# A change to a kernel

A Trainium2 kernel in raw Bass. Each change is traced through the code before it is run; then its result is given, and at the end why.

## The inputs

The reference program's inputs, by name, type and shape:

~~~text
x: float32 [2, 1024, 256]
cond_1024: float32 [2, 256]
L0_cond_router_w: float32 [8, 256]
L0_cond_router_t_w: float32 [8, 256]
L0_cond_router_bias: float32 [8]
L0_cond_sw1: float32 [512, 256]
L0_cond_sw3: float32 [512, 256]
L0_cond_sw2: float32 [256, 512]
L0_cond_rw1: float32 [8, 128, 256]
L0_cond_rw2: float32 [8, 256, 128]
L0_attn_inproj_f: float32 [256, 1024]
L0_attn_conv_w_f: float32 [512, 4]
L0_attn_conv_b_f: float32 [512]
L0_attn_xproj_f: float32 [512, 48]
L0_attn_dt_w_f: float32 [16, 512]
L0_attn_dt_b_f: float32 [512]
L0_attn_Alog_f: float32 [512, 16]
L0_attn_Dp_f: float32 [512]
L0_attn_outproj_f: float32 [512, 256]
L0_attn_inproj_b: float32 [256, 1024]
L0_attn_conv_w_b: float32 [512, 4]
L0_attn_conv_b_b: float32 [512]
L0_attn_xproj_b: float32 [512, 48]
L0_attn_dt_w_b: float32 [16, 512]
L0_attn_dt_b_b: float32 [512]
L0_attn_Alog_b: float32 [512, 16]
L0_attn_Dp_b: float32 [512]
L0_attn_outproj_b: float32 [512, 256]
L0_attn_gate_w: float32 [512, 256]
L0_attn_gate_b: float32 [256]
L0_attn_proj_w: float32 [256, 256]
L0_attn_proj_b: float32 [256]
L0_ffn_phi: float32 [256, 64, 32]
L0_ffn_W: float32 [64, 256, 256]
L0_ffn_b: float32 [64, 256]
~~~

## The kernel

This version passes the check below. Parts that the changes do not touch are left out, as marked.

~~~python
# ... lines 1 to 3 stand in the diff
from concourse import mybir
F32 = mybir.dt.float32
F32R = mybir.dt.float32r
ALU = mybir.AluOpType
ACT = mybir.ActivationFunctionType
AX_X = mybir.AxisListType.X
P = 128
BATCH, SEQ, DM = 2, 1024, 256
TOKENS = BATCH * SEQ
CT = 512
KC = DM // P
SHARED, EXPERTS, EXPERT_H, TOP_K = 512, 8, 128, 2
SU = SHARED // P
UNITS = SU + EXPERTS
def split_products(nc, out, lhs, rhs, first, last):
    for i, (x, y) in enumerate(((0, 0), (0, 1), (1, 0))):
        mm = nc.tensor.matmul(out, lhs[x], rhs[y], start=first and i == 0, stop=last and i == 2)
    return mm
def wait(eng, semaphore, value):
    if isinstance(value, int) and value <= 0:
        return
    eng.wait_ge(semaphore, value)
def moe_phase(nc, a, cond, ahead):
    with ExitStack() as ctx:
# ... lines 28 to 31 left out
        def sem(name):
            return ctx.enter_context(nc.semaphore("moe_" + name))
        NT = TOKENS // P
        CB, NC = SEQ // CT, TOKENS // CT
# ... lines 36 to 93 left out
        def _(sp):
# ... lines 95 to 104 left out
            ahead.load_vectors(sp, a)
            ahead.load_weights(sp, a, 0)
            for c in range(NC):
                b, h = divmod(c, CB)
                if c == 2:
                    for cc in range(KC):
                        sp.wait_ge(stored[0][cc], 16)
                    ahead.load_tokens(sp, cond, 0)
                for cc in range(KC):
                    sp.wait_ge(second_read, KC * c + cc + 1)
                    sp.dma_start(cond[2 * b, :, cc, h * CT:(h + 1) * CT], out_sb[:, cc, :]
                                 ).then_inc(stored[0][cc], 16)
                    sp.wait_ge(turned_back, KC * c + cc + 1)
                    sp.dma_start(cond[2 * b + 1, :, cc, (CB - 1 - h) * CT:(CB - h) * CT], rev_sb[:, cc, :]
# ... lines 119 to 122 left out
        def _(pe):
# ... lines 124 to 138 left out
            def chunk(c, first_chunk=False):
                xs = [[x_s[i][:, k, bass.ds(c * CT, CT)] for i in range(2)] for k in range(KC)]
                def hidden(u):
# ... lines 142 to 158 left out
                    else:
                        for t in range(CT // P):
                            for i in range(2):
                                gates = comb_s[i][:, t, u - SU:u - SU + 1].to_broadcast([P, P])
                                mm = nc.tensor.matmul(factor[:, t * P:(t + 1) * P], gates, ident_s[:],
# ... lines 164 to 188 left out
        def _(act):
            def high(s):
# ... lines 191 to 196 left out
                nc.scalar.activation(part(s, 0), SPLITS[s][0], ACT.Copy).then_inc(high_done, 1)
# ... lines 198 to 200 left out
            nc.scalar.activation(ident_s[:], ident[:], ACT.Copy).then_inc(ident_done, 1)
            act.wait_ge(summed, 1)
            nc.scalar.activation(prob[:], score[:], ACT.Sigmoid).then_inc(probs_done, 1)
            def high_hidden(c, u):
# ... lines 205 to 209 left out
                nc.scalar.activation(hid_s[0][:, u % HB, :], hid[:, u % 2, :], ACT.Copy).then_inc(hid_high, 1)
            def chunk(c, first_chunk=False):
# ... lines 212 to 221 left out
                for cc in range(KC):
# ... lines 223 to 225 left out
                    nc.scalar.activation(out_sb[:, cc, :], second[:, cc, :], ACT.Copy,
# ... lines 227 to 237 left out
        def _(dve):
# ... lines 239 to 244 left out
            nc.vector.tensor_copy(temb_wide[:], temb[:].unsqueeze(3).to_broadcast([P, KC, BATCH, P])
# ... lines 246 to 250 left out
            for b in range(BATCH):
                step = nc.vector.tensor_tensor(score[:, b * TPB:(b + 1) * TPB, :], logits[:, b * TPB:(b + 1) * TPB, :],
                                               t_logit[:, b, :].unsqueeze(1).to_broadcast([P, TPB, EXPERTS]), ALU.add)
# ... lines 254 to 256 left out
            link(nc.vector.tensor_tensor(score[:], prob[:], bias[:].unsqueeze(1).to_broadcast([P, NT, EXPERTS]), ALU.add))
            other = score[:].unsqueeze(2).to_broadcast([P, NT, EXPERTS, EXPERTS])
            own = score[:].unsqueeze(3).to_broadcast([P, NT, EXPERTS, EXPERTS])
            link(nc.vector.tensor_tensor(gt[:], other, own, ALU.is_gt))
            link(nc.vector.tensor_tensor(eq[:], other, own, ALU.is_equal))
            link(nc.vector.tensor_tensor(eq[:], eq[:], tri[:].unsqueeze(1).to_broadcast([P, NT, EXPERTS, EXPERTS]), ALU.mult))
# ... lines 263 to 265 left out
            link(nc.vector.tensor_tensor(comb[:], prob[:], mask[:], ALU.mult))
            link(nc.vector.tensor_reduce(den[:], comb[:], AX_X, ALU.add))
            link(nc.vector.tensor_scalar(big[:], den[:], 1e-9, None, ALU.is_gt))
            link(nc.vector.tensor_scalar(half[:], big[:], -1.0 / TOP_K, 1.0 / TOP_K, ALU.mult, ALU.add))
            link(nc.vector.tensor_scalar(den[:], den[:], 1e-9, None, ALU.add))
            link(nc.vector.reciprocal(rden[:], den[:]))
            link(nc.vector.tensor_tensor(rden[:], rden[:], big[:], ALU.mult))
            link(nc.vector.tensor_tensor(comb[:], comb[:], rden[:].unsqueeze(2).to_broadcast([P, NT, EXPERTS]), ALU.mult))
            link(nc.vector.tensor_tensor(mask[:], mask[:], half[:].unsqueeze(2).to_broadcast([P, NT, EXPERTS]), ALU.mult))
            link(nc.vector.tensor_tensor(comb[:], comb[:], mask[:], ALU.add))
            def chunk(c):
# ... lines 277 to 286 left out
                for u in range(UNITS):
                    dve.wait_ge(first_done, 2 * (UNITS * c + u) + 2)
                    dve.wait_ge(act_done, UNITS * c + u + 1)
                    wait(dve, hid_split, UNITS * c + u - 1)
                    nc.vector.tensor_tensor(hid[:, u % 2, :], act_h[:, u % 2, :], first[:, u % 3, 1, :],
                                            ALU.mult).then_inc(hid_done, 1)
                    if u >= 1:
                        low_hidden(u - 1)
                low_hidden(UNITS - 1)
                for cc in range(KC):
                    dve.wait_ge(second_read, KC * c + cc + 1)
                    wait(dve, stored[1][cc], 16 * c)
                    nc.vector.tensor_copy(rev_sb[:, cc, :], out_sb[:, cc, ::-1]).then_inc(turned_back, 1)
            chunk(0)
            with dve.Fori(1, NC) as c:
                chunk(c)
DIN, NST, DTR, TAPS = 512, 16, 16, 4
DC = DIN // P
GROUPS = 2 * BATCH
HALVES = SEQ // CT
PASSES = 2
Q = DC // PASSES
RG = 4
# ... lines 310 to 316 stand in the diff
IN_AT = (4, 7, 8, 11)
OUT_AT = (13, 15)
X_AT, DT_AT = 19, (21, 23)
CONV_AT = (9, 11, 13, 15)
TANH_AT = (13, 16, 17, 19)
SCALE_AT = (18, 20)
SOFT_AT = (3, 5)
ROWS_AT, NEXT_SOFT_AT = 22, (25, 27)
ADD_TAP_AT = (11, 12, 14, 16)
STEP_AT, NEXT_STEP_AT = 11, 30
TAP_AT = (18, 23, 27, 30)
SILU_AT = (27, 31, 35, 37)
# ... lines 329 to 334 stand in the diff
    def step(k, p):
        return [use for q in range(Q) for use in ((0, ("dt", k, p, q)), (1, ("z", k, p, q)))]
    order = feed(0)
    for k in range(BLOCKS):
        order += step(k, 1)
        if k + 1 < BLOCKS:
            order += [(dc % 2, ("u", k + 1, dc)) for dc in range(DC)]
        if k > 0:
            order += [(cc, ("out", k - 1, cc)) for cc in range(KC)]
        if k + 1 < BLOCKS:
            order += [(0, ("x", k + 1))] + step(k + 1, 0)
    order += [(cc, ("out", BLOCKS - 1, cc)) for cc in range(KC)]
    uses, count = {}, [0, 0]
    for bank, use in order:
        count[bank] += 1
        uses[use] = count[bank]
    return uses
class GateLoads:
    def __init__(self, nc, ctx):
        self.weights = ctx.enter_context(nc.sbuf_tensor("gate_weights", [P, 2 * KC, DM], F32))
        self.bias = ctx.enter_context(nc.sbuf_tensor("gate_bias", [P, KC], F32))
        self.loaded = ctx.enter_context(nc.semaphore("gate_loaded"))
    def load(self, sp, a):
        for dst, name in ((self.weights, "gatew"), (self.bias, "gateb")):
            sp.dma_start(dst[:], a[name]).then_inc(self.loaded, 16)
class FirstLoads:
    def __init__(self, nc, ctx):
        def sb(name, shape):
            return ctx.enter_context(nc.sbuf_tensor("scan_" + name, shape, F32))
        self.inw = sb("inw", [P, KC, 2 * DIN])
        self.xw = sb("xw", [P, DC, DTR + 2 * NST])
        self.dtw = sb("dtw", [DTR, DIN])
        self.vec = sb("vec", [P, 2, DC, NST + TAPS + 3])
        self.xin = sb("xin", [P, KC, CT])
        self.vecs, self.weights, self.xin_in = (ctx.enter_context(nc.semaphore("scan_" + n)) for n in ("vecs", "weights", "xin_in"))
        self.inw_in = [ctx.enter_context(nc.semaphore(f"scan_inw_in{k}")) for k in range(2)]
    def load_weights(self, sp, a, g):
        for k in range(2):
            sp.dma_start(self.inw[:, :, k * DIN:(k + 1) * DIN], a["inw"][g % 2][:, :, k * DIN:(k + 1) * DIN]
                         ).then_inc(self.inw_in[k], 16)
        for dst, name in ((self.xw, "xw"), (self.dtw, "dtw")):
            sp.dma_start(dst[:], a[name][g % 2]).then_inc(self.weights, 16)
    def load_vectors(self, sp, a):
        sp.dma_start(self.vec[:], a["vecs"]).then_inc(self.vecs, 16)
# ... lines 379 to 385 stand in the diff
        def ps(name, shape):
            return ctx.enter_context(nc.psum_tensor("scan_" + name, shape, F32))
        def sem(name):
            return ctx.enter_context(nc.semaphore("scan_" + name))
        inw, xw, dtw, vec, xin = ahead.inw, ahead.xw, ahead.dtw, ahead.vec, ahead.xin
        outw = sb("outw", [P, DC, DM])
        ident = sb("ident", [P, P])
        diag = sb("diag", [P, 2, DC, P])
        neg_a, cw, cb, dtb, dp = (vec[:, :, :, lo:hi] for lo, hi in (
            (0, NST), (NST, NST + TAPS), *((NST + TAPS + j, NST + TAPS + j + 1) for j in range(3))))
        u = sb("u", [P, DC, TAPS - 1 + SEQ])
        uc = sb("uc", [P, UCR, DC, CT])
        first_tap = sb("first_tap", [P, CT])
        th = sb("th", [P, 2, CT])
        thz = sb("thz", [P, Q, CT])
        dbl = sb("dbl", [DTR + 2 * NST, CT])
        delta, du, sz = (sb(n, [P, PASSES, Q, CT]) for n in ("delta", "du", "sz"))
        relu = sb("relu", [P, Q, CT])
        bc = sb("bc", [P, RG, 2, NR, CT])
        dbu = sb("dbu", [P, DBR, Q, CT])
        hc = sb("hc", [P, HCR, CT])
        carry = sb("carry", [P, DC, NST])
        yo = sb("yo", [P, KC, CT])
        ysum = ps("ysum", [P, Q, CT])
        hs = ps("hs", [P, HSR, CT])
        pb = ps("pb", [P, 2, CT])
        vecs, weights, xin_in, inw_in = ahead.vecs, ahead.weights, ahead.xin_in, ahead.inw_in
        outw_in, ident_in = sem("outw_in"), sem("ident_in")
        neg_done, zeroed, diag_done = sem("neg_done"), sem("zeroed"), sem("diag_done")
        bank_ready = [sem(f"bank_ready{i}") for i in range(2)]
        bank_free = [sem(f"bank_free{i}") for i in range(2)]
        u_done, tap_done, tap_added = sem("u_done"), sem("tap_done"), sem("tap_added")
        conv, uc_done, th_done, thz_done = sem("conv"), sem("uc_done"), sem("th_done"), sem("thz_done")
        bc_out = sem("bc_out")
        bc_in = [sem(f"bc_in{r}") for r in range(RG)]
# ... lines 421 to 426 stand in the diff
        USES = bank_uses()
        block = ctx.enter_context(nc.Block())
        def add_tap(engine, eng, k, dc):
            eng.wait_ge(tap_done, DC * k + dc + 1)
            engine.tensor_tensor(uc[:, k % UCR, dc, :], uc[:, k % UCR, dc, :], first_tap[:], ALU.add
                                 ).then_inc(tap_added, 1)
        def steps(engine, eng, k, p):
            w = PASSES * k + p
            for q in range(Q):
                eng.wait_ge(soft, 3 * Q * w + 2 * Q + q + 1)
                engine.tensor_tensor(delta[:, p, q, :], delta[:, p, q, :], relu[:, q, :], ALU.add
                                        ).then_inc(delta_done, 1)
            eng.wait_ge(uc_done, DC * (k + 1))
            for q in range(Q):
                eng.wait_ge(delta_done, Q * w + q + 1)
                engine.tensor_tensor(du[:, p, q, :], delta[:, p, q, :], uc[:, k % UCR, Q * p + q, :], ALU.mult
                                        ).then_inc(du_done, 1)
        @block.sync
        def _(sp):
            def load_outw(g):
                sp.dma_start(outw[:], a["outw"][g % 2]).then_inc(outw_in, 16)
            def rows(k):
                sp.wait_ge(bank_free[0], USES["x", k])
                sp.dma_start(bc_rows[k], dbl[DTR:DTR + 2 * NST, :]).then_inc(bc_out, 16)
# ... lines 451 to 457 stand in the diff
            def store(k):
                g, h = divmod(k, HALVES)
                for cc in range(KC):
                    sp.wait_ge(bank_free[cc], USES["out", k, cc])
                sp.dma_start(y_all[g][:, :, h * CT:(h + 1) * CT], yo[:]).then_inc(yo_stored, 16)
# ... lines 463 to 469 stand in the diff
                    for q in range(Q):
                        sp.wait_ge(bank_ready[0], USES["dt", k, 1, q])
                        sp.wait_ge(bank_ready[1], USES["z", k, 1, q])
                    if h == HALVES - 1:
                        ahead.load_weights(sp, a, g + 1)
                    ahead.load_tokens(sp, cond, k + 1)
                if k > 0:
                    store(k - 1)
                    if h == 0:
                        load_outw(g)
                if k + 1 < BLOCKS:
                    rows(k + 1)
            store(BLOCKS - 1)
            sp.wait_ge(yo_stored, 16 * BLOCKS)
        @block.tensor
        def _(pe):
            def claim(bank, *key):
                wait(pe, bank_free[bank], USES[key] - 1)
            def in_proj(k, dc):
                claim(dc % 2, "u", k, dc)
                if dc == 0:
                    pe.wait_ge(inw_in[0], 16 * (k // HALVES + 1))
# ... lines 492 to 496 left out
            def x_proj(k):
                pe.wait_ge(weights, 32 * (k // HALVES + 1))
                claim(0, "x", k)
                for dc in range(DC):
                    pe.wait_ge(uc_done, DC * k + dc + 1)
                    mm = nc.tensor.matmul(pb[0:DTR + 2 * NST, 0, :], xw[:, dc, :], uc[:, k % UCR, dc, :],
# ... lines 503 to 509 left out
            def z_gate(k, p, q):
                dc = Q * p + q
                claim(1, "z", k, p, q)
                if p == 0 and q == 0:
                    pe.wait_ge(inw_in[1], 16 * (k // HALVES + 1))
                for c in range(KC):
                    mm = nc.tensor.matmul(pb[:, 1, :], inw[:, c, DIN + dc * P:DIN + (dc + 1) * P], xin[:, c, :],
                                          start=(c == 0), stop=(c == KC - 1))
                mm.then_inc(bank_ready[1], 1)
            def dt_z(k, p, q):
                step_size(k, p, q)
                z_gate(k, p, q)
            def out_proj(k, cc, tiles=range(DC)):
                pe.wait_ge(yg_done, DC * k + tiles[-1] + 1)
                if k % HALVES == 0:
                    pe.wait_ge(outw_in, 16 * (k // HALVES + 1))
                claim(cc, "out", k, cc)
                for dc in tiles:
                    mm = nc.tensor.matmul(pb[:, cc, :], outw[:, dc, cc * P:(cc + 1) * P], uc[:, k % UCR, dc, :],
                                          start=(dc == 0), stop=(dc == DC - 1))
                if tiles[-1] == DC - 1:
                    mm.then_inc(bank_ready[cc], 1)
# ... lines 532 to 538 stand in the diff
                        nc.tensor.matmul(ysum[:, q, :], diag[:, k // HALVES % 2, Q * p + q, :], uc[:, k % UCR, Q * p + q, :],
                                         start=False, stop=False)
                    nc.tensor.matmul(ysum[:, q, :], ident[:], hc[:, s % HCR, :],
                                     start=(n == 0), stop=(n == NST - 1)).then_inc(ysum_done, 1)
            for dc in range(DC):
                in_proj(0, dc)
            x_proj(0)
            for q in range(Q):
                step_size(0, 0, q)
            for q in range(Q):
                z_gate(0, 0, q)
            pe.wait_ge(ident_in, 16)
            pe.wait_ge(diag_done, 2 * DC)
            for k in range(BLOCKS):
                for i in range(PASSES * NST):
                    if i in (0, 1):
                        dt_z(k, 1, i)
                    add_states(k, *divmod(i, NST))
                    if k + 1 < BLOCKS and i in IN_AT:
                        in_proj(k + 1, IN_AT.index(i))
                    if k > 0 and i in OUT_AT:
                        out_proj(k - 1, OUT_AT.index(i))
                    if k + 1 < BLOCKS and i == X_AT:
                        x_proj(k + 1)
                    if k + 1 < BLOCKS and i in DT_AT:
                        dt_z(k + 1, 0, DT_AT.index(i))
                    if k + 1 == BLOCKS and i in DT_AT:
                        out_proj(k, DT_AT.index(i), range(Q))
            for cc in range(KC):
                out_proj(BLOCKS - 1, cc, range(Q, DC))
        @block.scalar
        def _(act):
            def conv_in(k, dc):
                v = k // HALVES % 2
                bank = dc % 2
                act.wait_ge(bank_ready[bank], USES["u", k, dc])
                lo = TAPS - 1 + (k % HALVES) * CT
                nc.scalar.activation(u[:, dc, lo:lo + CT], pb[:, bank, :], ACT.Copy).then_inc(u_done, 1)
# ... lines 577 to 581 left out
                nc.scalar.activation(first_tap[:], u[:, dc, lo - TAPS + 1:lo - TAPS + 1 + CT], ACT.Copy,
# ... lines 583 to 587 left out
            def copy_rows(k):
                act.wait_ge(bank_ready[0], USES["x", k])
                wait(act, bc_out, 16 * k)
                nc.scalar.activation(dbl[:], pb[0:DTR + 2 * NST, 0, :], ACT.Copy).then_inc(bank_free[0], 1)
            def soft_in(k, p, q):
                dc = Q * p + q
                w = PASSES * k + p
                act.wait_ge(bank_ready[0], USES["dt", k, p, q])
                bias = dtb[:, k // HALVES % 2, dc]
                wait(act, delta_done, Q * (w - 1) + q + 1)
                wait(act, du_done, Q * (w - PASSES) + q + 1)
                nc.scalar.activation(delta[:, p, q, :], pb[:, 0, :], ACT.Abs, bias=bias).then_inc(soft, 1)
                nc.scalar.activation(relu[:, q, :], pb[:, 0, :], ACT.Relu, bias=bias).then_inc(bank_free[0], 1)
            def gate_tanh(k, p, q):
                act.wait_ge(bank_ready[1], USES["z", k, p, q])
                wait(act, bank_free[1], USES["z", k, p, q] - 1)
                nc.scalar.activation(thz[:, q, :], pb[:, 1, :], ACT.Tanh, scale=0.5).then_inc(thz_done, 1)
            def soft_exp(k, p, q):
                w = PASSES * k + p
                act.wait_ge(soft, 3 * Q * w + 2 * q + 1)
                nc.scalar.activation(delta[:, p, q, :], delta[:, p, q, :], ACT.Exp, scale=-1.0).then_inc(soft, 1)
            def soft_step(k, p, q):
                soft_in(k, p, q)
                gate_tanh(k, p, q)
                soft_exp(k, p, q)
            def soft_ln(k, p):
                w = PASSES * k + p
                for q in range(Q):
                    act.wait_ge(soft, 3 * Q * w + 2 * q + 2)
                    nc.scalar.activation(delta[:, p, q, :], delta[:, p, q, :], ACT.Ln, bias=1.0).then_inc(soft, 1)
            def keep(m):
# ... lines 619 to 629 stand in the diff
                if n == 0:
# ... lines 631 to 637 stand in the diff
                wait(act, yo_stored, 16 * k)
                act.wait_ge(bank_ready[cc], USES["out", k, cc])
                nc.scalar.activation(yo[:, cc, :], pb[:, cc, :], ACT.Copy, scale=0.5).then_inc(bank_free[cc], 1)
            act.wait_ge(vecs, 16)
            act.wait_ge(zeroed, 3)
            nc.scalar.activation(neg_a[:], neg_a[:], ACT.Exp).then_inc(neg_done, 1)
            for dc in range(DC):
                conv_in(0, dc)
                if dc >= 1:
                    conv_tanh(0, dc - 1)
            conv_tanh(0, DC - 1)
            copy_rows(0)
            for q in range(Q):
                soft_in(0, 0, q)
                soft_exp(0, 0, q)
            soft_ln(0, 0)
            act.wait_ge(neg_done, 2)
            for k in range(BLOCKS):
                for i in range(PASSES * NST):
                    decay(k, *divmod(i, NST))
                    if k == 0 and i < Q:
# ... lines 659 to 663 left out
                    if k + 1 < BLOCKS:
# ... lines 665 to 667 left out
                            conv_tanh(k + 1, TANH_AT.index(i))
                    if k > 0 and i in SCALE_AT:
                        scale_out(k - 1, SCALE_AT.index(i))
                    if k + 1 < BLOCKS:
                        if i == ROWS_AT:
                            copy_rows(k + 1)
                        if i in NEXT_SOFT_AT:
                            soft_step(k + 1, 0, NEXT_SOFT_AT.index(i))
                        if i == NEXT_SOFT_AT[-1] + 1:
                            soft_ln(k + 1, 0)
            for cc in range(KC):
                scale_out(BLOCKS - 1, cc)
        @block.gpsimd
        def _(pool):
            def inputs(k, p, n):
                m = PASSES * NST * k + p * NST + n
                if n == 0:
                    pool.wait_ge(du_done, Q * (PASSES * k + p + 1))
                if n % NR == 0 and p == 0:
                    pool.wait_ge(bc_in[n // NR], 16 * (k + 1))
# ... lines 688 to 702 stand in the diff
                if t == 1:
                    dve.wait_ge(tap_added, DC * k + dc + 1)
                else:
                    dve.wait_ge(conv, (TAPS - 2) * (DC * k + dc) + t - 1)
                lo = (k % HALVES) * CT + t
                nc.vector.scalar_tensor_tensor(uc[:, k % UCR, dc, :], u[:, dc, lo:lo + CT],
                                               cw[:, k // HALVES % 2, dc, t:t + 1], uc[:, k % UCR, dc, :],
                                               ALU.mult, ALU.add).then_inc(conv, 1)
            def silu(k, dc):
                dve.wait_ge(th_done, DC * k + dc + 1)
                nc.vector.scalar_tensor_tensor(uc[:, k % UCR, dc, :], th[:, dc % 2, :], 1.0, uc[:, k % UCR, dc, :],
                                               ALU.add, ALU.mult).then_inc(uc_done, 1)
            def gate_in(k, p, q):
                dve.wait_ge(thz_done, Q * (PASSES * k + p) + q + 1)
                wait(dve, yg_done, Q * (PASSES * (k - 1) + p) + q + 1)
                nc.vector.scalar_tensor_tensor(sz[:, p, q, :], thz[:, q, :], 1.0, pb[:, 1, :], ALU.add, ALU.mult
                                               ).then_inc(bank_free[1], 1)
            def gate_out(k, p, q):
                dc = Q * p + q
                dve.wait_ge(ysum_done, UB * k + (p + 1) * NST * Q - Q + q + 1)
                nc.vector.tensor_tensor(uc[:, k % UCR, dc, :], ysum[:, q, :], sz[:, p, q, :], ALU.mult
                                        ).then_inc(yg_done, 1)
            def scan(k, p, n):
                h = k % HALVES
                for q in range(Q):
                    dc = Q * p + q
                    m = PASSES * NST * k + p * NST + n
                    s = m * Q + q
                    dve.wait_ge(da_done, s + 1)
# ... lines 732 to 743 stand in the diff
                wait(dve, ysum_done, s - HCR + 1)
                nc.vector.tensor_tensor(hc[:, s % HCR, :], hs[:, s % HSR, :], bc[:, n // NR, 1, n % NR, :], ALU.mult
                                        ).then_inc(hc_done, 1)
            def between(k, j):
                if k + 1 < BLOCKS:
                    for dc in range(DC):
                        if j - TAP_AT[dc] in range(1, TAPS - 1):
                            tap(k + 1, dc, j - TAP_AT[dc])
                        if j == SILU_AT[dc]:
                            silu(k + 1, dc)
                    if j in NEXT_GATE_AT:
                        gate_in(k + 1, 0, NEXT_GATE_AT.index(j))
                if k == 0 and j in FIRST_GATE_AT:
                    gate_in(0, 0, FIRST_GATE_AT.index(j))
                if j in GATE_AT:
                    gate_in(k, 1, GATE_AT.index(j))
                if k > 0 and j in GATE_OUT_AT:
                    gate_out(k - 1, 1, GATE_OUT_AT.index(j))
                if j - 2 * NST in GATE_OUT_AT:
                    gate_out(k, 0, GATE_OUT_AT.index(j - 2 * NST))
            nc.vector.memset(u[:, :, 0:TAPS - 1], 0.0).then_inc(zeroed, 1)
            dve.wait_ge(vecs, 16)
            nc.vector.tensor_scalar(cw[:], cw[:], 0.5, None, ALU.mult).then_inc(zeroed, 1)
            nc.vector.tensor_scalar(cb[:], cb[:], 0.5, None, ALU.mult).then_inc(zeroed, 1)
            dve.wait_ge(neg_done, 1)
            dve.wait_ge(zeroed, 3)
            nc.vector.tensor_scalar(neg_a[:], neg_a[:], -1.0, None, ALU.mult).then_inc(neg_done, 1)
# ... lines 771 to 778 left out
            for d in range(2):
                for dc in range(DC):
                    nc.vector.tensor_scalar(diag[:, d, dc, :], ident[:], dp[:, d, dc], None, ALU.mult).then_inc(diag_done, 1)
            steps(nc.vector, dve, 0, 0)
            for k in range(BLOCKS):
                for i in range(PASSES * NST):
                    p, n = divmod(i, NST)
                    scan(k, p, n)
                    between(k, 2 * i)
                    for q in range(Q):
                        weigh(k, p, n, q)
                    between(k, 2 * i + 1)
            for q in range(Q):
                gate_out(BLOCKS - 1, 1, q)
# ... lines 793 to 813 left out
def mix_phase(nc, a, y_all, x1_rows, x1_stored, kept, gates):
    xt_s, xm_s = kept["xt_s"], kept["xm_s"]
    with ExitStack() as ctx:
# ... lines 817 to 820 left out
        def sem(name):
            return ctx.enter_context(nc.semaphore("mix_" + name))
        NC, CB = TOKENS // CT, SEQ // CT
        gw, gb, loaded_w = gates.weights, gates.bias, gates.loaded
# ... lines 825 to 849 left out
        def backward(t, k, c):
            b, h = divmod(c, CB)
            lo = b * SEQ + (CB - 1 - h) * CT
            return t[:, k, lo:lo + CT][:, ::-1]
        def piece_low(engine, eng, u):
            b, cc = divmod(u, KC)
# ... lines 856 to 858 left out
        def mix(engine, eng, c):
            for k in range(KC):
                eng.wait_ge(gate_done, KC * c + k + 1)
                eng.wait_ge(dif_done, KC * c + k + 1)
                engine.tensor_tensor(dif[:, c, k, :], dif[:, c, k, :], gate[:, c % 2, k, :], ALU.mult
                                        ).then_inc(mul_done, 1)
            for k in range(KC):
                eng.wait_ge(mul_done, KC * c + k + 1)
                if c >= 2:
                    eng.wait_ge(proj_mm, KC * (c - 1))
                engine.tensor_tensor(y[:, c % 2, k, :], dif[:, c, k, :], backward(yb, k, c), ALU.add
                                        ).then_inc(y_done, 1)
        TG = MT // 2
        block = ctx.enter_context(nc.Block())
        @block.sync
        def _(sp):
            for c in range(NC):
                b, h = divmod(c, CB)
                sp.dma_start(yf[:, :, c * CT:(c + 1) * CT], y_all[2 * b][:, :, h * CT:(h + 1) * CT]
                             ).then_inc(loaded_y[c], 16)
                hb = CB - 1 - h
# ... lines 880 to 885 stand in the diff
                    sp.dma_start(x1[:, :, b * SEQ:(b + 1) * SEQ], a["xT"][:, :, b * SEQ:(b + 1) * SEQ]
                                 ).then_inc(loaded_x[b], 16)
            sp.dma_start(kept["phi"][:], a["phi"][:, :, 0:CT]).then_inc(kept["loaded_phi"], 16)
            for b in range(BATCH):
                for j in range(TG):
                    sp.wait_ge(turn_read[j % 2], b * TG + j // 2 + 1)
                    sp.dma_start(x1_rows[:, b, 2 * j:2 * j + 2, :], turn_sb[:, j % 2, :].rearrange("p (m d) -> p m d", m=2)
                                 ).then_inc(x1_stored[j % 2], 16)
            for q in range(2):
                sp.wait_ge(x1_stored[q], 16 * BATCH * TG // 2)
        @block.tensor
        def _(pe):
            def gate_sums(c):
                pe.wait_ge(loaded_y[c], 2 * 16)
                if c >= 2:
                    pe.wait_ge(gate_done, KC * (c - 1))
                for cc in range(KC):
                    for k in range(2 * KC):
                        rhs = yf[:, k, c * CT:(c + 1) * CT] if k < KC else backward(yb, k - KC, c)
                        mm = nc.tensor.matmul(pg[:, c % 2, cc, :], gw[:, k, cc * P:(cc + 1) * P], rhs,
                                              start=(k == 0), stop=(k == 2 * KC - 1))
# ... lines 907 to 944 left out
        def _(act):
# ... lines 946 to 963 left out
            def turned_out(g):
                b, kind, j = g // (2 * TG), g // TG % 2, g % TG
                act.wait_ge(turned, g + 1)
                if kind == 0:
                    if b or j >= 2:
                        act.wait_ge(x1_stored[j % 2], 16 * (b * TG // 2 + j // 2))
                    nc.scalar.activation(turn_sb[:, j % 2, :], tr[:, g % 2, :], ACT.Copy).then_inc(turn_read[g % 2], 1)
                else:
                    high = nc.scalar.activation(xm_s[0][:, b, 2 * j:2 * j + 2, :],
                                                tr[:, g % 2, :].rearrange("p (m d) -> p m d", m=2), ACT.Copy)
                    if b == 0:
                        wait(act, low_done, j - 1)
                        nc.scalar.activation(whole[:, j % 2, :], tr[:, g % 2, :], ACT.Copy).then_inc(turn_read[g % 2], 1)
                    else:
                        high.then_inc(turn_high, 1)
            def piece_high(u):
                b, cc = divmod(u, KC)
                act.wait_ge(xm_done, u + 1)
                nc.scalar.activation(xt_s[0][:, cc, b, :], xm_t[:, cc, b, :], ACT.Copy).then_inc(xt_high, 1)
# ... lines 983 to 992 left out
            nc.scalar.activation(kept["phi_s"][0][:], kept["phi"][:], ACT.Copy).then_inc(phi_high, 1)
# ... lines 994 to 1032 left out
        def _(dve):
# ... lines 1034 to 1044 left out
            def two_over_sum(b, cc):
# ... lines 1046 to 1048 left out
                nc.vector.tensor_scalar(stat[:, u, 2:3], stat[:, u, 1:2], 2.0, None, ALU.mult).then_inc(sum_inv, 1)
            def threshold(b, ccs):
# ... lines 1051 to 1058 left out
                each(lambda cc, s: nc.vector.tensor_scalar(share[:, cc, :], share[:, cc, :], s[:, 4:5], None, ALU.mult))
                each(lambda cc, s: nc.vector.tensor_tensor_scan(cum[:, cc, :], ones[:], share[:, cc, :], 0.0,
                                                                ALU.mult, ALU.add))
# ... lines 1062 to 1065 left out
                each(lambda cc, s: nc.vector.tensor_tensor_reduce(share[:, cc, :], mag[:, cc, :], cum[:, cc, :], 1.0, 0.0,
                                                                  ALU.mult, ALU.add, s[:, 5:6]))
                each(lambda cc, s: nc.vector.tensor_scalar(s[:, 6:7], below[:, cc, SEQ:SEQ + 1], 3.0e38, s[:, 5:6],
                                                           ALU.mult, ALU.add))
                for cc in ccs:
                    s = stat[:, KC * b + cc, :]
                    nc.vector.scalar_tensor_tensor(xm_t[:, cc, b, :], mag[:, cc, :], s[:, 6:7],
                                                   x1[:, cc, b * SEQ:(b + 1) * SEQ], ALU.is_ge, ALU.mult,
                                                   accum_out=s[:, 7:8]).then_inc(xm_done, 1)
            def half_sum(b):
                for cc in range(KC):
                    dve.wait_ge(xm_done, KC * b + cc + 1)
                    nc.vector.tensor_scalar(kept["half_sum"][:, cc, b:b + 1], stat[:, KC * b + cc, 7:8], 0.5, None, ALU.mult
# ... lines 1079 to 1108 left out
def ffn_phase(nc, a, x1_rows, kept, out):
    xt_s, xm_s, half_sum, phi, phi_s, ident = (kept[n] for n in ("xt_s", "xm_s", "half_sum", "phi", "phi_s", "ident"))
    loaded_phi, phi_split = kept["loaded_phi"], kept["phi_split"]
    with ExitStack() as ctx:
# ... lines 1113 to 1116 left out
        def sem(name):
            return ctx.enter_context(nc.semaphore("ffn_" + name))
# ... lines 1119 to 1187 left out
        def _(pe):
# ... lines 1189 to 1197 left out
            def combine(c, m, last=False):
                if m == 0:
                    pe.wait_ge(y_sb, JT * (c + 1))
                elif last:
# ... lines 1202 to 1204 left out
                bank = (oy, tb)[m % 2] if last else oy
# ... lines 1206 to 1271 left out
            for m in range(MT):
                combine(NCH - 1, m, last=True)
        @block.scalar
        def _(act):
            def turn_out(c, m):
                act.wait_ge(et_turned, 2 * (MT * c + m) + 1)
                wait(act, out_done, MT * (c - 1) + m + 1)
                nc.scalar.activation(et[:, 0, :, m * P:(m + 1) * P], tb[:].rearrange("p (j s) -> p j s", j=JT),
                                     ACT.Copy).then_inc(et_act, 1)
            def chunk(c, final=False):
                for m in range(MT):
                    t = MT * c + m
                    wait(act, diff_done, t - 1)
                    for b in range(BATCH):
                        act.wait_ge(l_done, BATCH * t + b + 1)
                        nc.scalar.activation(lsb[:, m % 2, b, :], lg[:, b, :], ACT.Copy).then_inc(l_copied, 1)
# ... lines 1288 to 1306 left out
                if not final:
                    act.wait_ge(loaded_phi, 16 * (c + 2))
                    act.wait_ge(l_done, BATCH * MT * (c + 1))
                    nc.scalar.activation(phi_s[0][:], phi[:], ACT.Copy).then_inc(phi_high, 1)
# ... lines 1311 to 1320 left out
        def _(dve):
# ... lines 1322 to 1332 left out
            def add_output(c, m, last=False):
                dve.wait_ge(out_done, MT * c + m + 1)
                dve.wait_ge(alpha_done, MT * c + m + 1)
                bank = (oy, tb)[m % 2] if last else oy
                for b in range(BATCH):
                    step = nc.vector.scalar_tensor_tensor(acc[:, m, b, :], acc[:, m, b, :], alpha[:, bass.ds(c, 1), m, b],
                                                          bank[:, b * DM:(b + 1) * DM], ALU.mult, ALU.add)
                step.then_inc(acc_done, 1)
            def chunk(c, first=False, final=False):
# ... lines 1342 to 1367 left out
                for cc in range(KC):
                    nc.vector.tensor_scalar(slots[:, 1, cc, :], sl[:, 1, cc, :], 0.5, half_sum[:, cc, 1:2], ALU.mult, ALU.add
# ... lines 1370 to 1378 left out
                for j in range(JT):
                    dve.wait_ge(y_mm, JT * c + j + 1)
                    bank = oy if j % 2 == 0 else tb
                    nc.vector.tensor_tensor(y[:, j], bank[:].rearrange("p (b e) -> p b e", b=BATCH),
                                            ebias[:, j:j + 1, :].to_broadcast([P, BATCH, DM]), ALU.add
# ... lines 1384 to 1392 left out
            for c in range(1, NCH):
                link(nc.vector.tensor_tensor(den[:], den[:], alpha[:, c], ALU.mult))
                link(nc.vector.tensor_tensor(den[:], den[:], part[:, c], ALU.add))
            link(nc.vector.reciprocal(rden[:], den[:]))
            for m in range(MT):
                add_output(NCH - 1, m, last=True)
                dve.wait_ge(acc_done, MT * (NCH - 1) + m + 1)
                dve.wait_ge(res_loaded[m % 2], 16 * (m // 2 + 1))
                for b in range(BATCH):
                    last = nc.vector.scalar_tensor_tensor(xres[:, m % 2, b, :], acc[:, m, b, :], rden[:, m, b:b + 1],
                                                          xres[:, m % 2, b, :], ALU.mult, ALU.add)
                last.then_inc(res_done, 1)
# ... lines 1405 to 1426 left out
        "rw1T": rows(g["L0_cond_rw1"].transpose(2, 0, 1).reshape(DM, -1)),
        "rw2T": np.ascontiguousarray(g["L0_cond_rw2"].transpose(2, 0, 1)),
    }
def mix_and_ffn(nc, a, y_all, x1_rows, out, gates):
    with ExitStack() as ctx:
        kept = {name: ctx.enter_context(nc.sbuf_tensor(name, shape, F32)) for name, shape in (
            ("ident", [P, P]),
            ("phi", [P, KC, CT]),
            ("half_sum", [P, KC, BATCH]),
        )}
        for name, shape in (("xt_s", [P, KC, BATCH, SEQ]), ("xm_s", [P, BATCH, MT, DM]), ("phi_s", [P, KC, CT])):
            kept[name] = [ctx.enter_context(nc.sbuf_tensor(f"{name}{i}", shape, F32R)) for i in range(2)]
        for name in ("loaded_phi", "phi_split"):
            kept[name] = ctx.enter_context(nc.semaphore(name))
        x1_stored = [ctx.enter_context(nc.semaphore(f"x1_stored{q}")) for q in range(2)]
        mix_phase(nc, a, y_all, x1_rows, x1_stored, kept, gates)
        ffn_phase(nc, a, x1_rows, kept, out)
def build(nc, a, out):
    cond = nc.dram_tensor("cond", [GROUPS, P, KC, SEQ], F32).ap()
    bc_rows = nc.dram_tensor("bc_rows", [GROUPS * HALVES, 2 * NST, CT], F32).ap()
# ... lines 1447 to 1457 stand in the diff
    from concourse.bass_utils import run_bass_kernel_spmd
    arrays = {**moe_inputs(inputs), **mamba_inputs(inputs), **mix_inputs(inputs), **ffn_inputs(inputs), **CONST}
    arrays = {f"in_{k}": np.ascontiguousarray(v) for k, v in arrays.items()}
    nc = bacc.Bacc("TRN2", target_bir_lowering=False, num_devices=1)
    a = {k[3:]: nc.dram_tensor(k, v.shape, F32, kind="ExternalInput").ap() for k, v in arrays.items()}
    out = nc.dram_tensor("out", [BATCH, SEQ, DM], F32, kind="ExternalOutput").ap()
    build(nc, a, out)
    r = run_bass_kernel_spmd(nc, [arrays], core_ids=[0])
    return r.results[0]["out"]
~~~

## The check

Each version is built for the chip and then run in the instruction-level simulator with its race detector on. The run must end, and the outputs must be finite and agree with the reference within bounds. A version can fail by a data race, a semaphore race, a deadlock, NaN or inf, wrong values, a read of memory that it has not written, or a refusal by the build. The simulator fills memory that was never written with NaN and refuses most reads of bytes that still belong to an earlier tile.

## Change 1, to the kernel above

~~~diff
--- before.py
+++ after.py
@@ -1,3 +1,4 @@
+import itertools
 from contextlib import ExitStack
 import numpy as np
 import concourse.bass as bass
@@ -310,7 +311,7 @@
 NR = NST // RG
 UB = PASSES * NST * Q
 BLOCKS = GROUPS * HALVES
-HCR = 9
+HCR = 10
 HSR = 4
 DBR = 3
 UCR = 3
@@ -329,6 +330,20 @@
 GATE_AT, NEXT_GATE_AT = (6, 10), (51, 55)
 FIRST_GATE_AT = (0, 3)
 GATE_OUT_AT = (1, 2)
+def pool_tiles(m):
+    i = m % (PASSES * NST)
+    return tuple(range(Q)) if i in (0, 2, 4, 6, 8, 10, 18, 20, 22, 24, 26, 28) else ()
+POOL_LAG = 2
+_POOL = [(s % Q) in pool_tiles(s // Q) for s in range(BLOCKS * UB)]
+POOL_BEFORE = [0, *itertools.accumulate(int(x) for x in _POOL)]
+KEEP_BEFORE = [0, *itertools.accumulate((1 + (len(pool_tiles(m)) == 1)) * (m // (PASSES * NST) % HALVES == 0)
+                                        for m in range(BLOCKS * PASSES * NST))]
+def on_pool(s):
+    return _POOL[s]
+def by_pool(s):
+    return POOL_BEFORE[s]
+def by_dve(s):
+    return s - POOL_BEFORE[s]
 def bank_uses():
     def feed(k):
         return [(dc % 2, ("u", k, dc)) for dc in range(DC)] + [(0, ("x", k))] + step(k, 0)
@@ -379,7 +394,7 @@
     def load_tokens(self, sp, cond, k):
         g, h = divmod(k, HALVES)
         sp.dma_start(self.xin[:], cond[g][:, :, h * CT:(h + 1) * CT]).then_inc(self.xin_in, 16)
-def mamba_phase(nc, a, cond, bc_rows, y_all, ahead, gates):
+def mamba_phase(nc, a, cond, bc_rows, y_all, ahead):
     with ExitStack() as ctx:
         def sb(name, shape):
             return ctx.enter_context(nc.sbuf_tensor("scan_" + name, shape, F32))
@@ -421,6 +436,7 @@
         soft = sem("soft")
         delta_done, du_done = sem("delta_done"), sem("du_done")
         da_done, scan_done, dbu_done, hc_done = sem("da_done"), sem("scan_done"), sem("dbu_done"), sem("hc_done")
+        pool_hc_done = sem("pool_hc_done")
         ysum_done, yg_done = sem("ysum_done"), sem("yg_done")
         yo_stored = sem("yo_stored")
         carried = sem("carried")
@@ -451,7 +467,10 @@
                 sp.wait_ge(bc_out, 16 * (k + 1))
                 for r in range(RG):
                     wait(sp, dbu_done, PASSES * NST * (k - 1) + NST + NR * (r + 1))
-                    wait(sp, hc_done, UB * (k - 1) + Q * (NST + NR * (r + 1)))
+                    last = UB * (k - 1) + Q * (NST + NR * (r + 1))
+                    if k > 0:
+                        wait(sp, hc_done, by_dve(last))
+                        wait(sp, pool_hc_done, by_pool(last))
                     src = bc_rows[k].rearrange("(k r n) t -> r k (n t)", k=2, r=RG)[r]
                     sp.dma_start(bc[:, r].rearrange("p k n t -> p k (n t)"), src.partition_broadcast(P)
                                  ).then_inc(bc_in[r], 16)
@@ -463,7 +482,6 @@
             sp.dma_start(ident[:], a["ident"]).then_inc(ident_in, 16)
             load_outw(0)
             rows(0)
-            gates.load(sp, a)
             for k in range(BLOCKS):
                 g, h = divmod(k, HALVES)
                 if k + 1 < BLOCKS:
@@ -532,7 +550,10 @@
             def add_states(k, p, n):
                 for q in range(Q):
                     s = UB * k + (p * NST + n) * Q + q
-                    pe.wait_ge(hc_done, s + 1)
+                    if on_pool(s):
+                        pe.wait_ge(pool_hc_done, by_pool(s + 1))
+                    else:
+                        pe.wait_ge(hc_done, by_dve(s + 1))
                     if n == 0 and q == 0:
                         wait(pe, yg_done, Q * (PASSES * k + p))
                     if n == NST - 1:
@@ -619,11 +640,17 @@
                 k, i = divmod(m, PASSES * NST)
                 if m >= 0 and k % HALVES == 0:
                     p, n = divmod(i, NST)
-                    act.wait_ge(hc_done, Q * (m + 1))
-                    lo = Q * m % HSR
-                    nc.scalar.activation(carry[:, Q * p:Q * (p + 1), n:n + 1], hs[:, lo:lo + Q, CT - 1:CT], ACT.Copy
-                                         ).then_inc(carried, 1)
-                    act.wait_ge(carried, PASSES * NST * (k // HALVES) + i + 1)
+                    act.wait_ge(scan_done, Q * (m + 1))
+                    own = Q - len(pool_tiles(m))
+                    if own:
+                        lo = Q * m % HSR
+                        nc.scalar.activation(carry[:, Q * p:Q * p + own, n:n + 1], hs[:, lo:lo + own, CT - 1:CT], ACT.Copy
+                                             ).then_inc(carried, 1)
+                    if own < Q:
+                        lo = (Q * m + own) % HCR
+                        nc.scalar.activation(carry[:, Q * p + own:Q * (p + 1), n:n + 1],
+                                             hc[:, lo:lo + Q - own, CT - 1:CT], ACT.Copy).then_inc(carried, 1)
+                    act.wait_ge(carried, KEEP_BEFORE[m + 1])
             def decay(k, p, n):
                 m = PASSES * NST * k + p * NST + n
                 keep(m - HSR // Q)
@@ -631,7 +658,12 @@
                     act.wait_ge(delta_done, Q * (PASSES * k + p + 1))
                 for q in range(Q):
                     s = UB * k + (p * NST + n) * Q + q
-                    wait(act, hc_done, s - HSR + 1)
+                    before = s - HSR
+                    if before >= 0:
+                        if on_pool(before):
+                            act.wait_ge(scan_done, before + 1)
+                        else:
+                            act.wait_ge(hc_done, by_dve(before + 1))
                     nc.scalar.activation(hs[:, s % HSR, :], delta[:, p, q, :], ACT.Exp,
                                          scale=neg_a[:, k // HALVES % 2, Q * p + q, n:n + 1]).then_inc(da_done, 1)
             def scale_out(k, cc):
@@ -688,15 +720,35 @@
                 wait(pool, scan_done, Q * (m - DBR + 1))
                 row = bc[:, n // NR, 0, n % NR, :].unsqueeze(1).to_broadcast([P, Q, CT])
                 nc.gpsimd.tensor_tensor(dbu[:, m % DBR], du[:, p], row, ALU.mult).then_inc(dbu_done, 1)
+            def weigh(m):
+                k, i = divmod(m, PASSES * NST)
+                p, n = divmod(i, NST)
+                tiles = pool_tiles(m)
+                if not tiles:
+                    return
+                s = Q * m + tiles[0]
+                pool.wait_ge(scan_done, Q * (m + 1))
+                if k % HALVES == 0:
+                    pool.wait_ge(carried, KEEP_BEFORE[m + 1])
+                if len(tiles) == 1:
+                    states, row = hc[:, s % HCR, :], bc[:, n // NR, 1, n % NR, :]
+                else:
+                    states = hc[:, s % HCR:s % HCR + Q, :]
+                    row = bc[:, n // NR, 1, n % NR, :].unsqueeze(1).to_broadcast([P, Q, CT])
+                nc.gpsimd.tensor_tensor(states, states, row, ALU.mult).then_inc(pool_hc_done, len(tiles))
             for k in range(BLOCKS):
                 for i in range(PASSES * NST):
                     inputs(k, *divmod(i, NST))
+                    if PASSES * NST * k + i >= POOL_LAG:
+                        weigh(PASSES * NST * k + i - POOL_LAG)
                     if k + 1 < BLOCKS and i in ADD_TAP_AT:
                         add_tap(nc.gpsimd, pool, k + 1, ADD_TAP_AT.index(i))
                     if i == STEP_AT:
                         steps(nc.gpsimd, pool, k, 1)
                     if k + 1 < BLOCKS and i == NEXT_STEP_AT:
                         steps(nc.gpsimd, pool, k + 1, 0)
+            for m in range(BLOCKS * PASSES * NST - POOL_LAG, BLOCKS * PASSES * NST):
+                weigh(m)
         @block.vector
         def _(dve):
             def tap(k, dc, t):
@@ -732,12 +784,17 @@
                     if q == 0:
                         dve.wait_ge(dbu_done, m + 1)
                         if h == 1:
-                            dve.wait_ge(carried, PASSES * NST * (k // HALVES) + p * NST + n + 1)
-                    nc.vector.tensor_tensor_scan(hs[:, s % HSR, :], hs[:, s % HSR, :], dbu[:, m % DBR, q, :],
+                            dve.wait_ge(carried, KEEP_BEFORE[m - PASSES * NST + 1])
+                    if on_pool(s):
+                        wait(dve, ysum_done, s - HCR + 1)
+                    states = hc[:, s % HCR, :] if on_pool(s) else hs[:, s % HSR, :]
+                    nc.vector.tensor_tensor_scan(states, hs[:, s % HSR, :], dbu[:, m % DBR, q, :],
                                                  0.0 if h == 0 else carry[:, dc, n:n + 1], ALU.mult, ALU.add
                                                  ).then_inc(scan_done, 1)
             def weigh(k, p, n, q):
                 s = UB * k + (p * NST + n) * Q + q
+                if on_pool(s):
+                    return
                 dve.wait_ge(scan_done, s + 1)
                 if n % NR == 0 and p == 0 and q == 0:
                     dve.wait_ge(bc_in[n // NR], 16 * (k + 1))
@@ -880,6 +937,7 @@
                 sp.dma_start(yb[:, :, b * SEQ + hb * CT:b * SEQ + (hb + 1) * CT],
                              y_all[2 * b + 1][:, :, hb * CT:(hb + 1) * CT]).then_inc(loaded_y[c], 16)
                 if c == 0:
+                    gates.load(sp, a)
                     for dst, name in ((pw, "projw"), (prb, "projb"), (rv, "temb_T"), (kept["ident"], "ident")):
                         sp.dma_start(dst[:], a[name]).then_inc(loaded_c, 16)
                 if h == 0:
@@ -1447,11 +1505,11 @@
     y_all = nc.dram_tensor("y_all", [GROUPS, P, KC, SEQ], F32).ap()
     x1_rows = nc.dram_tensor("x1_rows", [P, BATCH, MT, DM], F32).ap()
     with ExitStack() as outer:
-        gates = GateLoads(nc, outer)
         with ExitStack() as ctx:
             ahead = FirstLoads(nc, ctx)
             moe_phase(nc, a, cond, ahead)
-            mamba_phase(nc, a, cond, bc_rows, y_all, ahead, gates)
+            mamba_phase(nc, a, cond, bc_rows, y_all, ahead)
+        gates = GateLoads(nc, outer)
         mix_and_ffn(nc, a, y_all, x1_rows, out, gates)
 def kernel(**inputs):
     from concourse import bacc
~~~

### Trace

1. Hunks in order.
 - `itertools` is imported.
 - `HCR` goes from 9 to 10.
 - `pool_tiles`, `POOL_LAG`, `KEEP_BEFORE`, `on_pool`, `by_pool` and `by_dve` are added.
 - `mamba_phase` loses `gates`.
 - Semaphore `pool_hc_done` is added.
 - The SP `bc` refill waits on two counters.
 - `gates.load` leaves the mamba phase.
 - PE `add_states` picks a counter.
 - ACT `keep` waits on `scan_done` and may read `hc`; ACT `decay` picks its wait.
 - GpSimd gains `weigh`.
 - The DVE scan may write `hc`, and DVE `weigh` skips Pool tiles.
 - `gates.load` enters the mix phase, and `GateLoads` is allocated after the mamba phase.

2. Helpers. Q = DC // PASSES = 2, NST = 16, UB = 64, BLOCKS = 8. `pool_tiles` returns (0, 1) for twelve even i and () otherwise, never one tile. `KEEP_BEFORE` therefore gains 1 per m in even blocks. In `keep`, `own` is 2 or 0, so exactly one copy increments `carried` by 1, which agrees. `_POOL` has 512 entries and `POOL_BEFORE` has 513. The largest index used is `by_pool(s + 1)` = 512, in bounds.

3. Slots of `hc`. A Pool pair starts at s = 2m, so s % 10 is 0, 2, 4, 6 or 8, and `hc[:, s % HCR:s % HCR + Q, :]` never wraps. With 9 slots it would. With 10, m = 4 gives 8:10, and m = 10 gives 0:2. `keep` uses `(Q * m + own) % HCR` with own = 0, the same slots.

4. Does the scan overwrite an `hc` slot still in use? For s = 20 (m = 10) DVE waits `ysum_done` for 11, so PE finished s = 10. PE had waited for that product. For a Pool tile in an even block, Pool itself waited `carried` before multiplying in place, so ACT's read of the unweighted state is also past. Non-Pool tiles keep `wait(dve, ysum_done, s - HCR + 1)`. Closed.

5. The in-place product. `weigh` waits `scan_done` for Q * (m + 1), and for even k also `KEEP_BEFORE[m + 1]`. At m = 0 these are 2 and 1. ACT reads `hc` in `keep(0)` before that. PE waits `pool_hc_done` for `by_pool(s + 1)`: 1 and 2. One instruction adds 2 on completion, and both tiles belong to it, so the wait for 1 is also met only by finished data. Only Pool increments this counter, so no other increment can meet the wait. The Trainium skill's overview says compute semaphores step by 1. Does an increment of 2 break a rule there? It states no refusal of a larger compute increment; a small build risk stays.

6. Slots of `hs` (PSUM, four 2 KiB banks). `decay` at s reuses the slot of s - 4. For a Pool tile the only DVE reader is the scan, covered by `scan_done` for `before + 1`. For a DVE tile the product reads it last, covered by `hc_done` for `by_dve(before + 1)`. Example m = 3, s = 6: before = 2 (m = 1, DVE), and by_dve(3) = 3 - 2 = 1, the first DVE product. `keep(m - 2)` is earlier in ACT's own stream and ACT waits for its completion. Closed.

7. `keep` on a DVE tile. Formerly it waited `hc_done`, so the DVE product had left the bank. Now `act.wait_ge(scan_done, Q * (m + 1))` precedes the read of `hs[:, lo:lo + own, CT - 1:CT]`. DVE's product of the same tile waits `scan_done` for s + 1 and reads the same bank. For m = 1, ACT reads banks 2 and 3 while DVE may read 2 or 3. Nothing writes, so the values are safe: scans are complete and the overwriting `decay` is ordered. The skill's PSUM page warns that two engines reading one bank and quadrant at once is a collision on hardware. No line orders the two reads. Whether the check's detector reports two reads is open; as a memory race it needs a writer, and there is none.

8. Carry. At h = 1 DVE waits `KEEP_BEFORE[m - 32 + 1]`; for k = 1, i = 0 this is 1, set by `keep(0)`. For i = 31 it is 32; `keep(31)` runs in `decay` of m = 33, well before m = 63. Overwriting `carry` in block 2 waits `scan_done` for Q * (m + 1), beyond the block 1 reader. Closed.

9. Cycles. Pool at position m issues `inputs(m)`, then `weigh(m - 2)`, which needs scan m - 2 and `keep(m - 2)` at the start of ACT `decay(m)`. ACT needs for that scans through m - 2 and, in `decay(m - 1)`, DVE's products of m - 3, which DVE issues before scan m - 2. DVE scan m needs `inputs(m)`, behind `weigh(m - 3)`, whose keep is in `decay(m - 1)`. No back edge. DVE at a Pool scan needs PE at m - 5, and that product is issued at Pool position m - 3. Closed.

10. The other stages. The first `tap` on DVE is at j = 19 (i = 9) and needs Pool's `add_tap` at 11. Pool before it needs scan 8 and `keep(8)` in `decay(10)`, while `decay(10)` waits only scans of m = 8. DVE has products through 9 issued already. The second is at j = 24 (i = 12, after scan 12): Pool position 12 needs scan 10 and `keep(10)` in `decay(12)`, both behind. The third is at j = 28 against position 14 and the fourth at j = 31 against position 16, where `weigh(12)` and `weigh(14)` are empty. `conv_in(0)` at ACT 9 needs PE 4, whose `keep(4)` is in `decay(6)`. `copy_rows` at 22 needs PE 19; its `keep(18)` is in `decay(20)`. `gate_out` needs PE at m = 15 or 31; the last Pool products there are 10 and 28, issued at Pool positions 12 and 30. No cycle.

11. `bc`. Pool's product reads a row that `inputs` on the same engine has awaited through `bc_in`. The refill for r = 0 waits all tiles before m = 20 of the previous block on both counters, including Pool's m = 18. After the loop, `weigh` runs for m = 254 and 255; i = 30 and 31 have no tiles, so it returns.

12. Operands. GpSimd touches `hc` and `bc`, both SBUF. The scan has one PSUM tensor input, `hs`, beside SBUF `dbu`, and for a Pool tile writes SBUF. All start at partition 0, so the quadrant rule is met.

13. Gate weights. `hc` grows by 2 KiB per partition and `GateLoads` frees about 4 KiB in that phase, so space falls. Both DMAs now run in the mix SP stream at c == 0. The semaphore `loaded_w` still receives 32; its waits are in lines left out. The printed phase takes `gates.loaded` by name, and the total is unchanged.

14. Weighing. Data ordering, counts and cycles all close. The riskiest new access is the in-place product on `hc`, closed by `pool.wait_ge(carried, KEEP_BEFORE[m + 1])`. The remaining doubt is the unordered pair of PSUM reads in step 7, a bank conflict if the detector counts reads. A pass is the likelier forecast, with the bank conflict next.

Verdict before the run: it passes the check (chance of passing: 66 in 100).

### Result

The version failed with a data race.

~~~text
PsumBankConflict: PSUM bank conflict (core 0): Activation READ(scan_hs) and the earlier DVE READ(scan_hs) both use PSUM bank 4, partitions 0-31, and nothing orders them: the earlier instruction is DVE instruction #172 and engine Activation is only synchronized with DVE instructions through #171.
Prior Instruction I-6384 : DVE TensorTensor wait:S[scan_scan_done]>=3 out=[dt.float32@scan_hc_set+1024:[[5120, 128], [1, 512]]] in=[dt.float32@scan_hs_set+1024:[[2048, 128], [1, 512]], dt.float32@scan_bc_set+2560:[[16384, 128], [1, 512]]] op=AluOpType.mult  update:S[scan_hc_done]++1
Current Instruction I-3238 : ACT Activation wait:S[scan_scan_done]>=4 out=[dt.float32@scan_carry_set+1:[[64, 128], [16, 2]]] in=[dt.float32@scan_hs_set+1535:[[2048, 128], [512, 2]], 0, 1, 0] func=ActivationFunctionType.Copy  update:S[scan_carried]++1
~~~

## Trying a fix

Step 7 found this fault. In the message, `scan_done` >= 4 is ACT's `keep(1)`, reading two banks from offset 1535; >= 3 is DVE's product for s = 2, instruction #172, in bank 4. ACT's order reaches only scan #171. `hc_done` must order that read.

~~~diff
--- before.py
+++ after.py
@@ -644,4 +644,5 @@
                     own = Q - len(pool_tiles(m))
                     if own:
+                        act.wait_ge(hc_done, by_dve(Q * m + own))
                         lo = Q * m % HSR
                         nc.scalar.activation(carry[:, Q * p:Q * p + own, n:n + 1], hs[:, lo:lo + own, CT - 1:CT], ACT.Copy
~~~

For m = 1 the new wait is `by_dve(4)` = 2, both DVE products, so `keep` reads `hs` after them. Pool pairs keep only `scan_done`, since their copy reads `hc`. `decay(m)` already awaits the products of m - 2, so taking both slightly earlier adds no cycle; the original `keep` did likewise. Space is unchanged. A second fault in later blocks or in the moved gate loads is the remaining risk. Chance of passing: 88 in 100.

The patched version passed the check.

The run confirms the forecast: the conflict is gone and no second fault appears in the simulator; the patched version was not run on a chip. The patch cures the fault. For the tiles that DVE weighs it restores the order that `keep` had, so ACT's `hs` copy no longer overlaps DVE's products of the same m; the Pool weighing and its `hc` copy stay. `decay` needs no such mend, since its DVE branch already waits `hc_done`.

## Why change 1 failed

The rule that decides the case is in the message and on the Trainium skill's PSUM page: two engines may not use one bank and quadrant at once, reads included. Before the change, `act.wait_ge(hc_done, Q * (m + 1))` in `keep` protected these lines. On a chip the skill gives `PSUM_COLLISION`, status 1004 and mostly wrong data for colliding readers.

The trace in hindsight. Step 7 found the exact pair and even the case m = 1, then set it aside: "as a memory race it needs a writer, and there is none". A conflict over a PSUM bank needs no writer, and the same step had just cited the PSUM page, which counts reads against reads. It also said "the values are safe", although that page reports wrong data for colliding readers. Step 14 then left the conflict as a remaining doubt and forecast a pass.

Step 6 holds for the overwrite of `hs`, which is all that it takes up. Step 5 left the increment of 2 as a small build risk; the failing version reached the simulator, and the patched version keeps that increment and passes. Step 5's "1 and 2" for PE at m = 0 recount correctly.

Three details are wrong without bearing on the result. In step 2, index 512 is reached by `by_dve(s + 1)`, not by `by_pool(s + 1)`, since tile 511 is a DVE tile; it is still in bounds. In step 7, "banks 2 and 3" are slots of `hs`; the message shows that slot 2 is PSUM bank 4. In step 9, a Pool scan has even m, so m - 5 is odd and its product is DVE's own, issued earlier in DVE's stream, not at Pool position m - 3. PE also needs the Pool products of earlier m, the latest possible being m - 6 at Pool position m - 4, so there is still no cycle.

To carry over. When a wait on a PSUM tile's last reader is weakened to a wait on its producer, list every other engine that may still read or write that bank × quadrant: two unordered reads by different engines are already a conflict, with no writer needed.
